# Two mixture-of-experts half-steps around differential attention on four batches

A Trainium2 kernel in raw Bass, and a series of changes to it. Each change is traced through the code, then its result is given.

Each of two expert passes layer-normalises x on the vector and gpsimd engines, routes every token to two experts, and scatters the rows through gpsimd into per-expert regions of the DRAM tensor `rows`. The `experts` sections then take 128-row slots through a ring of 8: sync loads a slot, the tensor engine runs the two expert matmuls with scalar and vector helping between PSUM banks, and gpsimd scatters the outputs to `results`. Between the passes, `merge` adds the weighted results back and `attention` runs for each batch. Every engine has its own program of Python loops and `Fori` loops, and only counted semaphores order one engine against another. `Steps` orders dependent instructions within the vector and gpsimd programs by counting `dve_step` and `pool_step`.

## The inputs

The reference program's inputs, by name, type and shape:

~~~text
L0_attn_x: float32 [4, 1024, 128]
L0_attn_w_q12: float32 [128, 256]
L0_attn_w_k12: float32 [128, 256]
L0_attn_w_v: float32 [128, 128]
L0_attn_lambda_q1: float32 [128]
L0_attn_lambda_k1: float32 [128]
L0_attn_lambda_q2: float32 [128]
L0_attn_lambda_k2: float32 [128]
L0_ffn_Wr: float32 [8, 128]
L0_ffn_br: float32 [8]
L0_ffn_W1: float32 [8, 512, 128]
L0_ffn_b1: float32 [8, 512]
L0_ffn_W2: float32 [8, 128, 512]
L0_ffn_b2: float32 [8, 128]
L0_ffn_gamma: float32 [128]
L0_ffn_beta: float32 [128]
~~~

## The kernel

This version passes the check below. Parts that the changes do not touch are left out, as marked.

~~~python
import concourse.bass as bass
from concourse import mybir
from contextlib import ExitStack
F32 = mybir.dt.float32
F32R = mybir.dt.float32r
I32 = mybir.dt.int32
ALU = mybir.AluOpType
ACT = mybir.ActivationFunctionType
AX_X = mybir.AxisListType.X
P = 128
class Steps:
    def __init__(self, eng, sem):
        self.eng, self.sem, self.start, self.n = eng, sem, 0, 0
    def begin(self, start):
        self.start, self.n = start, 0
    def then(self, ins):
        ins.then_inc(self.sem, 1)
        self.n += 1
        self.eng.wait_ge(self.sem, self.start + self.n)
def macaron_kernel(nc, x_in, w_q12, w_k12, w_v, lq1, lk1, lq2, lk2, Wr, br, W1, b1, W2, b2, gamma, beta, out):
    BATCHES, S, D = x_in.shape
    E, F, _ = W1.shape
    TB = S // P
    NT = BATCHES * TB
    N = BATCHES * S
    FC = F // P
    PAIRS = 2 * TB
    REGION = N + P
    ROW = D + 1
    SLOTS = -(-(2 * N // P + E - 1) // 8) * 8
    RING = 8
    LAPS = SLOTS // RING
    EPS = 1e-5
    SCALE = float(D) ** -0.25
    LAMBDA_INIT = 0.8
    OUT_GAIN = (1.0 - LAMBDA_INIT) ** -2
    QG = 4
    assert D == P and S == TB * P and F % P == 0 and SLOTS % RING == 0 and TB % QG == 0
    assert SLOTS - 2 * N // P <= 8
    rows = nc.dram_tensor("rows", [E * REGION + P, ROW], F32).ap()
    results = nc.dram_tensor("results", [2 * N, D], F32).ap()
    ctx = ExitStack()
    with ctx:
        def sb(name, cols, dt=F32, parts=P):
            return ctx.enter_context(nc.sbuf_tensor(name, [parts, cols], dt))
        def sem(name):
            return ctx.enter_context(nc.semaphore(name))
        banks = ctx.enter_context(nc.psum_tensor("banks", [P, 8 * 512], F32))
        def bank(i, a=0, b=512):
            return banks[:, i * 512 + a:i * 512 + b]
# ... lines 51 to 71 left out
        G = E * TB
# ... lines 73 to 85 left out
        xh, xl = sb("xh", 2 * P, F32R), sb("xl", 2 * P, F32R)
        zb = sb("zb", PAIRS * D)
        xn = sb("xn", TB * D)
        xnh, xnl = sb("xnh", S, F32R), sb("xnl", S, F32R)
# ... lines 90 to 94 left out
        dT = scratch[:, 4 * S:4 * S + TB * QG * P]
        at = [0]
        def lent(n):
            at[0] += n
            return scratch[:, at[0] - n:at[0]]
        xt, hs, hT, ys = lent(RING * ROW), lent(2 * F), lent(2 * F), lent(RING * D)
        cmp1, cmp2 = lent(E * NT)[0:1, :], lent(SLOTS * E)[0:1, :]
        eidf, offf, roff = (lent(SLOTS)[0:1, :] for _ in range(3))
# ... lines 103 to 109 left out
        (x_loaded, w_loaded, small_loaded, masks_made, pool_step, dve_step, wT_ps, w_half, w1_sb, w2_sb, wr_ps,
         lam_in, lam_ps, lam_exp, ln_stats, ln_rstd, rows_ready, rows_copied, tgtT_ps, tgtT_sb, logits_ps,
         gap_ready, gap_exp, cnt_ready, prefix_ps, slots_ready, table_ready, pads_sent,
         xT_ps, xh_ready, xl_ready, h_ps, h_sb, hT_ps, hT_sb, y_ps, y_sb,
         z_used, xn_ready, xnT_ps, xnh_ready, xnl_ready, proj_ps, projh_ready, projl_ready,
         v_ps, v_sb, s_ps, nb_ready, p_ready, diff_ready, dT_ps, dT_sb, oT_ps, oT_sb, o_ps, ob_ready,
         ss_ready, so_ready, x_done, stored) = (sem(n) for n in (
            "x_loaded", "w_loaded", "small_loaded", "masks_made", "pool_step", "dve_step", "wT_ps", "w_half",
            "w1_sb", "w2_sb", "wr_ps", "lam_in", "lam_ps", "lam_exp", "ln_stats", "ln_rstd", "rows_ready",
            "rows_copied", "tgtT_ps", "tgtT_sb", "logits_ps", "gap_ready", "gap_exp", "cnt_ready",
            "prefix_ps", "slots_ready", "table_ready", "pads_sent", "xT_ps", "xh_ready",
# ... lines 121 to 123 left out
            "ob_ready", "ss_ready", "so_ready", "x_done", "stored"))
        xt_loaded = [sem(f"xt_loaded{r}") for r in range(RING)]
        rows_sent = [sem(f"rows_sent{par}") for par in range(2)]
        went_by = sem("went_by")
        z_loaded = [sem(f"z_loaded{h}") for h in range(2)]
        y_sent = [sem(f"y_sent{r}") for r in range(RING)]
        def cols(t, i, n):
            return t[:, i * n:(i + 1) * n] if isinstance(i, int) else t[:, bass.ds(i * n, n)]
        x_v = x_in.rearrange("b (p j) d -> b p (j d)", p=P)
        out_v = out.rearrange("b (p j) d -> b p (j d)", p=P)
        results_v = results.rearrange("(b p j) d -> b p (j d)", p=P, b=BATCHES)
        rowbuf_v = rowbuf[:, :].rearrange("p (a j k r) -> p a j k r", a=2, j=TB, k=2)
        dest_v = dest[:, :].rearrange("p (t k) -> p t k", k=2)
        slot_v = slot[:, :].rearrange("p (a j k) -> p a j k", a=2, k=2)
        xt_v = xt.rearrange("p (r c) -> p r c", r=RING)
        def by_expert(t):
            return t[:, :].rearrange("p (e t) -> p e t", e=E)
        def by_tile(t):
            return t[:, :].rearrange("p (e t) -> p t e", e=E)
        def over_experts(t):
            return t[:, :].unsqueeze(2).broadcast_to([P, TB, E])
        def over_tiles(t):
            return t[:, :].unsqueeze(2).broadcast_to([P, E, TB])
        N_SMALL = 13
        def wait_apart(eng, *waits):
            for sem, v in waits:
                eng.wait_ge(sem, v)
            eng.sem_inc(went_by, 1)
        block = ctx.enter_context(nc.Block())
        @block.sync
        def _(sp):
            for b in range(BATCHES):
                sp.dma_start(x[:, b * TB * D:(b + 1) * TB * D], x_v[b]).then_inc(x_loaded, 16)
            sp.dma_start(raw2.rearrange("d (e f) -> d e f", e=E), W2.rearrange("e d f -> d e f")).then_inc(w_loaded, 16)
            def experts(p):
                if p == 0:
                    sp.wait_ge(masks_made, 1)
                    sp.dma_start(rows[E * REGION:, :], padrows[:, :]).then_inc(pads_sent, 16)
                sp.wait_ge(table_ready, p + 1)
                for e in range(E):
                    at = sp.value_load(carry_i[0:1, e:e + 1], min_val=0, max_val=E * REGION)
                    sp.dma_start(rows[bass.ds(at, P), :], padrows[:, :]).then_inc(pads_sent, 16)
                sp.wait_ge(pads_sent, 16 * (1 + E * (p + 1)))
                for par in range(2):
                    sp.wait_ge(rows_sent[par], 16 * PAIRS * BATCHES // 2 * (p + 1))
                def load(lap, r, again):
                    s = lap * RING + r
                    at = sp.value_load(row_of[0:1, bass.ds(s, 1)], min_val=0, max_val=E * REGION)
                    if again:
                        wait_apart(sp, (xT_ps, SLOTS * p + s - RING + 1))
                        wait_apart(sp, (y_sent[r], 16 * (LAPS * p + lap)))
                    sp.dma_start(xt[:, r * ROW:(r + 1) * ROW], rows[bass.ds(at, P), :]).then_inc(xt_loaded[r], 16)
                for r in range(RING):
                    load(0, r, p > 0)
                with sp.Fori(1, LAPS) as lap:
                    for r in range(RING):
                        load(lap, r, True)
                for r in range(RING):
                    sp.wait_ge(y_sent[r], 16 * LAPS * (p + 1))
            def load_results(p, b):
                for h in range(2):
                    n = 2 * (BATCHES * p + b) + h
                    if n >= 2:
                        sp.wait_ge(z_used, n - 1)
                    c = slice(h * TB * D, (h + 1) * TB * D)
                    sp.dma_start(zb[:, c], results_v[b][:, c]).then_inc(z_loaded[h], 16)
            experts(0)
            for b in range(BATCHES):
                load_results(0, b)
            experts(1)
            for b in range(BATCHES):
                load_results(1, b)
                if b:
                    sp.wait_ge(x_done, b)
                    sp.dma_start(out_v[b - 1], x[:, (b - 1) * TB * D:b * TB * D]).then_inc(stored, 16)
            sp.wait_ge(x_done, BATCHES)
            sp.dma_start(out_v[BATCHES - 1], x[:, (BATCHES - 1) * TB * D:]).then_inc(stored, 16)
            sp.wait_ge(stored, 16 * BATCHES)
        @block.gpsimd
        def _(pool):
# ... lines 204 to 211 left out
            pool.iota(dest[:, :], [[2 * S, BATCHES], [2, TB], [1, 2]], base=0, channel_multiplier=2 * TB)
            pool.iota(base[:, :], [[REGION, E]], base=0, channel_multiplier=0, allow_small_or_imprecise_dtypes=True)
            pool.iota(first[:, :], [[-1, E], [0, TB]], base=E, channel_multiplier=0, allow_small_or_imprecise_dtypes=True)
            pool.iota(tile128[:, :], [[P, NT]], base=0, channel_multiplier=0, allow_small_or_imprecise_dtypes=True)
            steps.then(pool.iota(sidx[:, :], [[1, SLOTS]], base=0, channel_multiplier=0, allow_small_or_imprecise_dtypes=True))
            pool.affine_select(out=ident[:, :], in_=ident[:, :], compare_op=ALU.not_equal, fill=1.0, base=0,
                               pattern=[[-1, P]], channel_multiplier=1)
# ... lines 219 to 224 left out
            def rstd(n):
                wait_apart(pool, (ln_stats, n + 1))
                steps.then(pool.tensor_scalar(rs[:, :], mv[:, :].rearrange("p (j c) -> p j c", c=2)[:, :, 1], EPS, 0.0, ALU.add, ALU.add))
                pool.tensor_tensor(rs[:, :], rs[:, :], nhalf[:, :], ALU.pow).then_inc(ln_rstd, 1)
            def scatter(p, b, par):
                wait_apart(pool, (slots_ready, BATCHES * p + b + 1), (rows_copied, BATCHES * p + b + 1))
                for j in range(TB):
                    for k in range(2):
                        pool.indirect_dma_start(rows, bass.IndirectOffsetOnAxis(slot_v[:, par, j, k:k + 1], 0),
                                                rowbuf_v[:, par, j, k, :], None).then_inc(rows_sent[par], 16)
            def experts(p):
                def send(lap, r):
                    wait_apart(pool, (y_sb, SLOTS * p + lap * RING + r + 1))
                    pool.indirect_dma_start(results, bass.IndirectOffsetOnAxis(xt_v[:, r, D:ROW].bitcast(I32), 0),
                                            ys[:, r * D:(r + 1) * D], None, bounds_check=2 * N - 1,
                                            oob_is_err=False).then_inc(y_sent[r], 16)
                with pool.Fori(0, LAPS) as lap:
                    for r in range(RING):
                        send(lap, r)
            def attention(b):
                for g in range(TB // QG):
                    wait_apart(pool, (ss_ready, (TB // QG) * b + g + 1))
                    part = slice(g * QG, (g + 1) * QG)
                    steps.then(pool.tensor_scalar(so[:, part], ss[:, part], OUT_GAIN / D, OUT_GAIN * EPS, ALU.mult, ALU.add))
                    pool.tensor_tensor(so[:, part], so[:, part], nhalf[:, 0:QG], ALU.pow).then_inc(so_ready, 1)
            with pool.Fori(0, BATCHES // 2) as half:
                for par in range(2):
                    b = half * 2 + par
                    steps.begin(2 + b)
                    rstd(b)
                    scatter(0, b, par)
            experts(0)
            with pool.Fori(0, BATCHES // 2) as half:
                for par in range(2):
                    b = half * 2 + par
                    steps.begin(2 + BATCHES + 5 * b)
                    rstd(BATCHES + 3 * b)
                    rstd(BATCHES + 3 * b + 1)
# ... lines 263 to 265 left out
            experts(1)
            with pool.Fori(0, BATCHES) as b:
                steps.begin(2 + 6 * BATCHES + b)
                rstd(4 * BATCHES + b)
        @block.scalar
        def _(act):
# ... lines 272 to 283 left out
            def setup():
                for g in range(E):
                    act.wait_ge(wT_ps, 2 * g + 1)
                    act.activation(w1h[:, g * F:(g + 1) * F], bank(g % 2), ACT.Copy).then_inc(w_half, 1)
                    act.wait_ge(wT_ps, 2 * g + 2)
                    act.activation(w2T[:, g * F:(g + 1) * F], bank(2 + g % 2), ACT.Copy).then_inc(w2_sb, 1)
                act.wait_ge(lam_ps, 1)
                act.activation(lame[:, :], bank(5, 0, 2), ACT.Exp).then_inc(lam_exp, 1)
            def route(p, b, par):
                a = BATCHES * p + b
                act.wait_ge(rows_ready, a + 1)
                rb = rowbuf_v[:, par, :, 0, 0:D]
                act.activation(rowbuf_v[:, par, :, 1, 0:D], rb, ACT.Copy)
                act.activation(cols(tgt, b, TB * D).rearrange("p (j d) -> p j d", j=TB), rb, ACT.Copy).then_inc(rows_copied, 1)
                for i in range(2):
                    act.wait_ge(tgtT_ps, 2 * a + i + 1)
                    act.activation(tgtT[:, i * 512:(i + 1) * 512], bank(6 + i), ACT.Copy).then_inc(tgtT_sb, 1)
                act.wait_ge(gap_ready, a + 1)
                act.activation(ex[:, :], ex[:, :], ACT.Exp).then_inc(gap_exp, 1)
            def experts(p):
                def xh_part(s, u):
                    g = SLOTS * p + s
                    act.wait_ge(xT_ps, g + 1)
                    if p or not isinstance(s, int) or s >= 2:
                        act.wait_ge(h_ps, g - 1)
                    act.activation(xh[:, (u % 2) * P:(u % 2 + 1) * P], bank(u % 2, 0, P), ACT.Copy).then_inc(xh_ready, 1)
                def h_copy(s, u):
                    g, k = SLOTS * p + s, u % 2
                    act.wait_ge(h_ps, g + 1)
                    if p or not isinstance(s, int) or s >= 2:
                        act.wait_ge(hT_ps, g - 1)
                    act.activation(hs[:, k * F:(k + 1) * F], bank(2 + k), ACT.Copy).then_inc(h_sb, 1)
                xh_part(0, 0)
                for s in range(2):
                    xh_part(s + 1, s + 1)
                    h_copy(s, s)
                with act.Fori(1, SLOTS // 2 - 1) as i:
                    for u in range(2):
                        xh_part(i * 2 + u + 1, u + 1)
# ... lines 323 to 326 left out
            def attention(b):
# ... lines 328 to 336 left out
                def dT_copy(i):
                    act.wait_ge(dT_ps, TB * b + i + 1)
                    if i % QG == 0 and i:
                        act.wait_ge(oT_ps, (TB // QG) * b + i // QG)
                    act.activation(dT.rearrange("p (k q) -> p k q", k=TB)[:, :, (i % QG) * P:(i % QG + 1) * P],
                                   banks[:, 4 * 512:6 * 512].rearrange("p (k q) -> p k q", k=TB), ACT.Copy).then_inc(dT_sb, 1)
                def o_copy(g):
                    act.wait_ge(oT_ps, (TB // QG) * b + g + 1)
                    act.activation(oT[:, :], bank(6), ACT.Copy).then_inc(oT_sb, 1)
                def squares(g):
                    act.wait_ge(ob_ready, (TB // QG) * b + g + 1)
                    for q in range(QG):
                        i = g * QG + q
                        ins = act.activation(sq[:, i * D:(i + 1) * D], ob[:, q * D:(q + 1) * D], ACT.Square, accum_out=ss[:, i:i + 1])
                    ins.then_inc(ss_ready, 1)
# ... lines 352 to 368 left out
            setup()
            with act.Fori(0, BATCHES // 2) as half:
                for par in range(2):
                    route(0, half * 2 + par, par)
            experts(0)
            with act.Fori(0, BATCHES // 2) as half:
                for par in range(2):
                    attention(half * 2 + par)
                    route(1, half * 2 + par, par)
            experts(1)
        @block.tensor
        def _(pe):
            def three(o, ah, al, bh, bl, start=True, stop=True):
                pe.matmul(o, ah, bh, start=start, stop=False)
                pe.matmul(o, ah, bl, start=False, stop=False)
                return pe.matmul(o, al, bh, start=False, stop=stop)
            def setup():
                pe.wait_ge(masks_made, 1)
                pe.wait_ge(w_loaded, 32)
                for g in range(E):
                    if g >= 2:
                        pe.wait_ge(w1_sb, g - 1)
                        pe.wait_ge(w2_sb, g - 1)
                    for c in range(FC):
                        k = g * FC + c
                        ins = pe.transpose(bank(g % 2, c * P, (c + 1) * P), raw1[:, k * D:(k + 1) * D], ident[:, :])
                    ins.then_inc(wT_ps, 1)
                    for c in range(FC):
                        k = g * FC + c
                        ins = pe.transpose(bank(2 + g % 2, c * P, (c + 1) * P), raw2[:, k * P:(k + 1) * P], ident[:, :])
                    ins.then_inc(wT_ps, 1)
                pe.wait_ge(small_loaded, 16 * N_SMALL)
                pe.transpose(bank(4, 0, E), wr[:, :], ident[0:E, 0:E])
                pe.transpose(bank(4, E, E + E * FC), b1r, ident[0:E * FC, 0:E * FC]).then_inc(wr_ps, 1)
                pe.wait_ge(lam_in, 1)
                pe.matmul(bank(5, 0, 2), ones[:, :], lamp[:, :], start=True, stop=True).then_inc(lam_ps, 1)
            def route(p, b, par):
                a = BATCHES * p + b
                pe.wait_ge(rows_ready, a + 1)
                if p == 0:
                    if isinstance(b, int) and b == 0:
                        pass
                for i in range(2):
                    for j in range(4):
                        ins = pe.transpose(bank(6 + i, j * P, (j + 1) * P), rowbuf_v[:, par, 4 * i + j, 0, 0:D], ident[:, :])
                    ins.then_inc(tgtT_ps, 1)
                pe.wait_ge(tgtT_sb, 2 * a + 2)
                lo = bank(7, 0, G).rearrange("p (e t) -> p e t", e=E)
                for j in range(TB):
                    ins = pe.matmul(lo[:, :, j], tgtT[:, j * P:(j + 1) * P], wrT[:, :], start=True, stop=True)
                ins.then_inc(logits_ps, 1)
                pe.wait_ge(cnt_ready, a + 1)
                pe.matmul(bank(6, 0, G), upper[:, :], cnt[:, :], start=True, stop=True)
                pe.matmul(bank(6, G, 2 * G), ones[:, :], cnt[:, :], start=True, stop=True).then_inc(prefix_ps, 1)
            def experts(p):
                def later(s, n):
                    return p > 0 or not isinstance(s, int) or s >= n
                def turn_x(s, u):
                    g, r = SLOTS * p + s, u % RING
                    lap = s // RING if isinstance(s, int) else s_lap[0] + u // RING
                    pe.wait_ge(xt_loaded[r], 16 * (LAPS * p + lap + 1))
                    if later(s, 2):
                        pe.wait_ge(xl_ready, g - 1)
                    pe.transpose(bank(u % 2, 0, P), xt_v[:, r, 0:D], ident[:, :]).then_inc(xT_ps, 1)
                def first(s, u):
                    g, k = SLOTS * p + s, u % 2
                    e = pe.value_load(expert_of[0:1, bass.ds(s, 1)], min_val=0, max_val=E - 1)
                    pe.wait_ge(xl_ready, g + 1)
                    if later(s, 2):
                        pe.wait_ge(h_sb, g - 1)
                    three(bank(2 + k), xh[:, k * P:(k + 1) * P], xl[:, k * P:(k + 1) * P],
                          w1h[:, bass.ds(e * F, F)], w1l[:, bass.ds(e * F, F)]).then_inc(h_ps, 1)
                def turn_h(s, u):
                    g, k = SLOTS * p + s, u % 2
# ... lines 443 to 448 left out
                def second(s, u):
                    g, k = SLOTS * p + s, u % 2
                    e = pe.value_load(expert_of[0:1, bass.ds(s, 1)], min_val=0, max_val=E - 1)
                    pe.wait_ge(hT_sb, g + 1)
                    if later(s, 2):
                        pe.wait_ge(y_sb, g - 1)
                    for c in range(FC):
                        ins = pe.matmul(bank(6 + k, 0, D), hT[:, k * F + c * P:k * F + (c + 1) * P],
                                        w2T[:, bass.ds(e * F + c * D, D)], start=(c == 0), stop=(c == FC - 1))
                    ins.then_inc(y_ps, 1)
                def step(s, u):
                    known = isinstance(s, int)
                    if not known or s + 2 < SLOTS:
                        turn_x(s + 2, u + 2)
                    if not known or 0 <= s + 1 < SLOTS:
                        first(s + 1, u + 1)
                    if not known or 0 <= s < SLOTS:
                        turn_h(s, u)
                    if not known or s >= 1:
                        second(s - 1, u - 1)
                s_lap = [0]
                for s in range(-2, 3):
                    step(s, s)
                with pe.Fori(0, LAPS - 1) as lap:
                    s_lap[0] = lap
                    for u in range(3, RING + 3):
                        step(lap * RING + u, u)
                for s in range((LAPS - 1) * RING + 3, SLOTS + 1):
                    step(s, s)
            def attention(b):
# ... lines 479 to 504 left out
                def turn(i):
                    pe.wait_ge(diff_ready, TB * b + i + 1)
                    if i:
                        pe.wait_ge(dT_sb, TB * b + i)
                    else:
                        pe.wait_ge(v_sb, 2 * b + 2)
                    for k in range(TB):
                        ins = pe.transpose(bank(4 + k // 4, (k % 4) * P, (k % 4 + 1) * P), p1[i % 2][:, k * P:(k + 1) * P], ident[:, :])
                    ins.then_inc(dT_ps, 1)
                def values(g):
                    pe.wait_ge(dT_sb, TB * b + (g + 1) * QG)
                    for k in range(TB):
                        ins = pe.matmul(bank(6), v[:, k * D:(k + 1) * D], dT[:, k * QG * P:(k + 1) * QG * P],
                                        start=(k == 0), stop=(k == TB - 1))
                    ins.then_inc(oT_ps, 1)
                def turn_back(g):
                    pe.wait_ge(oT_sb, (TB // QG) * b + g + 1)
                    if g:
                        pe.wait_ge(ob_ready, (TB // QG) * b + g)
                    for q in range(QG):
                        ins = pe.transpose(bank(7, q * P, (q + 1) * P), oT[:, q * P:(q + 1) * P], ident[:, :])
                    ins.then_inc(o_ps, 1)
# ... lines 527 to 534 left out
                        turn_back(0)
                turn(TB - 1)
                values(1)
                turn_back(1)
            setup()
            pe.wait_ge(w1_sb, E)
            pe.wait_ge(w2_sb, E)
            with pe.Fori(0, BATCHES // 2) as half:
                for par in range(2):
                    route(0, half * 2 + par, par)
            pe.wait_ge(table_ready, 1)
            experts(0)
            with pe.Fori(0, BATCHES // 2) as half:
                for par in range(2):
                    attention(half * 2 + par)
                    route(1, half * 2 + par, par)
            pe.wait_ge(table_ready, 2)
            experts(1)
        @block.vector
        def _(dve):
            steps = Steps(dve, dve_step)
            ROUTE, MERGE, ATT = 27, 7, 40
            def setup():
                dve.wait_ge(masks_made, 1)
                for g in range(E):
                    dve.wait_ge(w_half, g + 1)
                    dve.tensor_tensor(w1l[:, g * F:(g + 1) * F], bank(g % 2), w1h[:, g * F:(g + 1) * F].bitcast(F32),
                                      ALU.subtract).then_inc(w1_sb, 1)
                dve.wait_ge(wr_ps, 1)
                dve.tensor_copy(wrT[:, :], bank(4, 0, E))
                dve.tensor_copy(b1c[:, :], bank(4, E, E + E * FC))
                dve.tensor_copy(by_expert(brt), over_tiles(brb))
                dve.tensor_copy(carry[:, :], base[:, :])
                dve.tensor_copy(qkwh[:, :], qkw[:, :])
                dve.tensor_copy(wvh[:, :], wv[:, :])
                dve.tensor_scalar(gammab[:, :], gammab[:, :], 0.5, None, ALU.mult)
                dve.tensor_scalar(betab[:, :], betab[:, :], 0.5, None, ALU.mult)
                dve.tensor_tensor(lamp[:, 0:1], lamv[:, 0:1], lamv[:, 1:2], ALU.mult)
                steps.then(dve.tensor_tensor(lamp[:, 1:2], lamv[:, 2:3], lamv[:, 3:4], ALU.mult))
                dve.tensor_tensor(qkwl[:, :], qkw[:, :], qkwh[:, :].bitcast(F32), ALU.subtract).then_inc(lam_in, 1)
                dve.tensor_tensor(wvl[:, :], wv[:, :], wvh[:, :].bitcast(F32), ALU.subtract)
                dve.wait_ge(lam_exp, 1)
                steps.then(dve.tensor_tensor(nlam[:, :], lame[:, 1:2], lame[:, 0:1], ALU.subtract))
                steps.then(dve.tensor_scalar(nlam[:, :], nlam[:, :], -LAMBDA_INIT, None, ALU.add))
            def stats(src, n):
                for j in range(TB):
                    ins = dve.bn_stats(st[:, j * 6:(j + 1) * 6], src(j))
                ins.then_inc(dve_step, 1)
                steps.n += 1
                wait_apart(dve, (dve_step, steps.start + steps.n))
                for j in range(TB):
                    ins = dve.bn_aggr(mv[:, j * 2:(j + 1) * 2], st[:, j * 6:(j + 1) * 6])
                ins.then_inc(ln_stats, 1)
                dve.wait_ge(ln_rstd, n + 1)
            def normalise(dst, src):
                for j in range(TB):
                    ins = dve.tensor_scalar(dst(j), src(j), mv[:, 2 * j:2 * j + 1], rs[:, j:j + 1], ALU.subtract, ALU.mult)
                return ins
            def route(p, b, half, par, n):
                a = BATCHES * p + b
                wait_apart(dve, (dve_step, steps.start + steps.n))
                stats(lambda j: cols(x, b * TB + j, D), n)
                if p or not isinstance(b, int):
                    pass
                dve.wait_ge(rows_sent[par], 16 * PAIRS * (BATCHES // 2 * p + half))
                normalise(lambda j: rowbuf_v[:, par, j, 0, 0:D], lambda j: cols(x, b * TB + j, D))
                dve.tensor_copy(rowbuf_v[:, par, :, :, D].bitcast(I32),
                                (dest_v[:, bass.ds(b * TB, TB), :])).then_inc(rows_ready, 1)
                dve.wait_ge(logits_ps, a + 1)
                steps.then(dve.tensor_tensor(lg[:, :], bank(7, 0, G), brt[:, :], ALU.add))
                for m, oh in ((m1, oh1), (m2, oh2)):
                    steps.then(dve.tensor_reduce(m[:, :], by_tile(lg), AX_X, ALU.max))
                    steps.then(dve.tensor_tensor(by_tile(eq), by_tile(lg), over_experts(m), ALU.is_equal))
                    steps.then(dve.tensor_tensor(eq[:, :], eq[:, :], first[:, :], ALU.mult))
                    steps.then(dve.tensor_reduce(kk[:, :], by_tile(eq), AX_X, ALU.max))
                    steps.then(dve.tensor_tensor(by_tile(oh), by_tile(eq), over_experts(kk), ALU.is_equal))
                    if oh is oh1:
                        steps.then(dve.scalar_tensor_tensor(lg[:, :], oh1[:, :], -3.0e38, lg[:, :], ALU.mult, ALU.add))
                dve.tensor_tensor(cnt[:, :], oh1[:, :], oh2[:, :], ALU.add).then_inc(cnt_ready, 1)
                dve.tensor_tensor(ex[:, :], m2[:, :], m1[:, :], ALU.subtract).then_inc(gap_ready, 1)
                dve.wait_ge(gap_exp, a + 1)
                steps.then(dve.tensor_scalar(den[:, :], ex[:, :], 1.0, None, ALU.add))
                w = cols(wts, b, 2 * TB).rearrange("p (t k) -> p t k", k=2)
                steps.then(dve.reciprocal(den[:, :], den[:, :]))
                dve.tensor_copy(w[:, :, 0], den[:, :])
                dve.tensor_tensor(w[:, :, 1], ex[:, :], den[:, :], ALU.mult)
                dve.wait_ge(prefix_ps, a + 1)
                steps.then(dve.tensor_tensor_scan(run[:, :], segm[:, :], bank(6, G, 2 * G), 0.0, ALU.mult, ALU.add))
                steps.then(dve.tensor_tensor(pos[:, :], run[:, :], bank(6, G, 2 * G), ALU.subtract))
                steps.then(dve.tensor_tensor(pos[:, :], pos[:, :], bank(6, 0, G), ALU.add))
                steps.then(dve.tensor_tensor(by_expert(pos), by_expert(pos), over_tiles(carry), ALU.add))
                steps.then(dve.tensor_tensor(carry[:, :], carry[:, :], by_expert(run)[:, :, TB - 1], ALU.add))
                sv = slotf[:, :].rearrange("p (t k) -> p t k", k=2)
                for k, oh in enumerate((oh1, oh2)):
                    steps.then(dve.tensor_tensor(eq[:, :], oh[:, :], pos[:, :], ALU.mult))
                    steps.then(dve.tensor_reduce(sv[:, :, k], by_tile(eq), AX_X, ALU.add))
                dve.tensor_copy(slot[:, par * 2 * TB:(par + 1) * 2 * TB], slotf[:, :]).then_inc(slots_ready, 1)
            def table():
                dve.tensor_copy(carry_i[:, :], carry[:, :])
                steps.then(dve.tensor_tensor(carry[:, :], carry[:, :], base[:, :], ALU.subtract))
                c1 = cmp1[:, :].rearrange("p (e t) -> p e t", e=E)
                steps.then(dve.tensor_tensor(c1, carry[0:1, :].unsqueeze(2).broadcast_to([1, E, NT]),
                                             tile128[:, :].unsqueeze(1).broadcast_to([1, E, NT]), ALU.is_gt))
                steps.then(dve.tensor_reduce(ntile[:, :], c1, AX_X, ALU.add))
                steps.then(dve.tensor_tensor_scan(tend[:, :], onesE[:, :], ntile[:, :], 0.0, ALU.mult, ALU.add))
                c2 = cmp2[:, :].rearrange("p (s e) -> p s e", e=E)
                steps.then(dve.tensor_tensor(c2, sidx[:, :].unsqueeze(2).broadcast_to([1, SLOTS, E]),
                                             tend[:, :].unsqueeze(1).broadcast_to([1, SLOTS, E]), ALU.is_ge))
                steps.then(dve.tensor_reduce(eidf[:, :], c2, AX_X, ALU.add))
                steps.then(dve.tensor_tensor(c2, c2, ntile[:, :].unsqueeze(1).broadcast_to([1, SLOTS, E]), ALU.mult))
                steps.then(dve.tensor_reduce(offf[:, :], c2, AX_X, ALU.add))
                steps.then(dve.tensor_tensor(offf[:, :], sidx[:, :], offf[:, :], ALU.subtract))
                steps.then(dve.tensor_scalar(offf[:, :], offf[:, :], float(P), None, ALU.mult))
                steps.then(dve.scalar_tensor_tensor(roff[:, :], eidf[:, :], float(REGION), offf[:, :], ALU.mult, ALU.add))
                dve.tensor_scalar(row_of[:, :], roff[:, :], float(E * REGION), None, ALU.min)
                steps.then(dve.tensor_scalar(expert_of[:, :], eidf[:, :], float(E - 1), None, ALU.min))
                dve.tensor_copy(carry[:, :], base[:, :]).then_inc(table_ready, 1)
            TABLE = 12
            def experts(p):
                def later(s, n):
                    return p > 0 or not isinstance(s, int) or s >= n
                def x_rest(s, u):
                    g, k = SLOTS * p + s, u % 2
                    dve.wait_ge(xh_ready, g + 1)
                    dve.tensor_tensor(xl[:, k * P:(k + 1) * P], bank(k, 0, P), xh[:, k * P:(k + 1) * P].bitcast(F32),
                                      ALU.subtract).then_inc(xl_ready, 1)
                def relu(s, u):
                    g, k = SLOTS * p + s, u % 2
                    e = dve.value_load(expert_of[0:1, bass.ds(s, 1)], min_val=0, max_val=E - 1)
                    dve.wait_ge(hT_ps, g + 1)
                    if later(s, 2):
                        dve.wait_ge(y_ps, g - 1)
                    for c in range(FC):
                        ins = dve.tensor_scalar(hT[:, k * F + c * P:k * F + (c + 1) * P], bank(4 + k, c * P, (c + 1) * P),
                                                b1c[:, bass.ds(e * FC + c, 1)], 0.0, ALU.add, ALU.max)
                    ins.then_inc(hT_sb, 1)
                def add_b2(s, u):
                    g, k, r = SLOTS * p + s, u % 2, u % RING
                    lap = s // RING if isinstance(s, int) else s_lap[0] + u // RING
                    e = dve.value_load(expert_of[0:1, bass.ds(s, 1)], min_val=0, max_val=E - 1)
                    dve.wait_ge(y_ps, g + 1)
                    if later(s, RING):
                        dve.wait_ge(y_sent[r], 16 * (LAPS * p + lap))
                    dve.tensor_tensor(ys[:, r * D:(r + 1) * D], bank(6 + k, 0, D), b2b[:, bass.ds(e * D, D)], ALU.add).then_inc(y_sb, 1)
                def step(s, u):
                    known = isinstance(s, int)
                    if not known or s + 2 < SLOTS:
                        x_rest(s + 2, u + 2)
                    if not known or 0 <= s < SLOTS:
                        relu(s, u)
                    if not known or s >= 1:
                        add_b2(s - 1, u - 1)
                s_lap = [0]
                for s in range(-2, 3):
                    step(s, s)
                with dve.Fori(0, LAPS - 1) as lap:
                    s_lap[0] = lap
                    for u in range(3, RING + 3):
                        step(lap * RING + u, u)
                for s in range((LAPS - 1) * RING + 3, SLOTS + 1):
                    step(s, s)
            def merge(p, b, par, n):
                def z(j, k):
                    at = 2 * j + k
                    return zb[:, at * D:(at + 1) * D]
                def r(j):
                    return xn[:, j * D:(j + 1) * D]
                def w(j, k):
                    return cols(wts, (b * TB + j) * 2 + k, 1)
                for h in range(2):
                    dve.wait_ge(z_loaded[h], 16 * (BATCHES * p + b + 1))
                    js = range(h * TB // 2, (h + 1) * TB // 2)
                    for j in js:
                        ins = dve.scalar_tensor_tensor(r(j), z(j, 0), w(j, 0), cols(tgt, b * TB + j, D), ALU.mult, ALU.add)
                    steps.then(ins)
                    for j in js:
                        ins = dve.scalar_tensor_tensor(r(j), z(j, 1), w(j, 1), r(j), ALU.mult, ALU.add)
# ... lines 712 to 720 left out
                if p:
                    ins.then_inc(x_done, 1)
                    dve.wait_ge(x_done, b + 1)
                else:
                    steps.then(ins)
            def attention(b, n):
# ... lines 727 to 737 left out
                def maxima(i):
                    for m in range(2):
                        c = slice(2 * i + m, 2 * i + m + 1)
                        dve.wait_ge(s_ps, 2 * (TB * b + i) + m + 1)
                        steps.then(dve.tensor_reduce(mx[:, c], banks[:, 2 * m * 512:(2 * m + 2) * 512], AX_X, ALU.max))
                        dve.tensor_scalar(nb[:, c], mx[:, c], -SCALE, None, ALU.mult).then_inc(nb_ready, 1)
                def difference(i):
                    c = slice(i, i + 1)
                    dve.wait_ge(p_ready, 2 * (TB * b + i) + 2)
                    dve.reciprocal(r1[:, c], l1[:, c])
                    steps.then(dve.reciprocal(r2[:, c], l2[:, c]))
                    steps.then(dve.tensor_scalar(cc[:, c], l1[:, c], r2[:, c], nlam[:, 0:1], ALU.mult, ALU.mult))
                    dve.scalar_tensor_tensor(p1[i % 2], p2[i % 2], cc[:, c], p1[i % 2], ALU.mult, ALU.add).then_inc(diff_ready, 1)
                def scale_values(g):
                    dve.wait_ge(o_ps, (TB // QG) * b + g + 1)
                    for q in range(QG):
                        i = g * QG + q
                        ins = dve.tensor_scalar(ob[:, q * D:(q + 1) * D], bank(7, q * P, (q + 1) * P), r1[:, i:i + 1], None, ALU.mult)
                    ins.then_inc(ob_ready, 1)
                def add_values(g):
                    dve.wait_ge(so_ready, (TB // QG) * b + g + 1)
                    for q in range(QG):
                        i = g * QG + q
                        xi = cols(x, b * TB + i, D)
                        ins = dve.scalar_tensor_tensor(xi, ob[:, q * D:(q + 1) * D], so[:, i:i + 1], xi, ALU.mult, ALU.add)
                    steps.then(ins)
                for i in range(TB):
                    maxima(i)
                    if i:
                        difference(i - 1)
                    if i == QG + 1:
                        scale_values(0)
                    if i == QG + 2:
                        add_values(0)
                difference(TB - 1)
                scale_values(1)
                add_values(1)
            def body(start, want, *parts):
                steps.begin(start)
                for f, args in parts:
                    f(*args)
                assert steps.n == want, steps.n
            setup()
            at = steps.n
            dve.wait_ge(x_loaded, 16 * BATCHES)
            R_, M_, A_ = 24, 7, 35
            with dve.Fori(0, BATCHES // 2) as half:
                for par in range(2):
                    b = half * 2 + par
                    steps.begin(at + b * R_)
                    if par or True:
                        pass
                    route(0, b, half, par, b)
                    assert steps.n == R_, steps.n
            at += BATCHES * R_
            steps.begin(at)
            table()
            at += TABLE
            assert steps.n == TABLE, steps.n
            experts(0)
            with dve.Fori(0, BATCHES // 2) as half:
                for par in range(2):
                    b = half * 2 + par
                    steps.begin(at + b * (M_ + A_ + R_))
                    merge(0, b, par, BATCHES + 3 * b)
                    assert steps.n == M_, steps.n
                    attention(b, BATCHES + 3 * b + 1)
                    assert steps.n == M_ + A_, steps.n
                    route(1, b, half, par, BATCHES + 3 * b + 2)
            at += BATCHES * (M_ + A_ + R_)
            steps.begin(at)
            table()
            at += TABLE
            experts(1)
            with dve.Fori(0, BATCHES // 2) as half:
                for par in range(2):
                    b = half * 2 + par
                    steps.begin(at + b * (M_ - 1))
                    merge(1, b, par, 4 * BATCHES + b)
_INS = ['L0_attn_x', 'L0_attn_w_q12', 'L0_attn_w_k12', 'L0_attn_w_v', 'L0_attn_lambda_q1', 'L0_attn_lambda_k1',
        'L0_attn_lambda_q2', 'L0_attn_lambda_k2', 'L0_ffn_Wr', 'L0_ffn_br', 'L0_ffn_W1', 'L0_ffn_b1', 'L0_ffn_W2',
        'L0_ffn_b2', 'L0_ffn_gamma', 'L0_ffn_beta']
_OUTS = [((4, 1024, 128), 'float32')]
def kernel(**inputs):
    import numpy as _np
    import concourse.bacc as _bacc
    from concourse import mybir as _mybir
    from concourse.bass_utils import run_bass_kernel_spmd as _run
    nc = _bacc.Bacc("TRN2", target_bir_lowering=False, num_devices=1)
    arrays, args = {}, []
    for name in _INS:
        a = _np.ascontiguousarray(inputs[name])
        arrays[f"in_{name}_dram"] = a
        args.append(nc.dram_tensor(f"in_{name}_dram", a.shape, _mybir.dt.from_np(a.dtype), kind="ExternalInput").ap())
    for i, (shape, dtype) in enumerate(_OUTS):
        dt = _mybir.dt.from_np(_np.dtype(dtype))
        args.append(nc.dram_tensor(f"out_{i}_dram", shape, dt, kind="ExternalOutput").ap())
    macaron_kernel(nc, *args)
    r = _run(nc, [arrays], core_ids=[0])
    return r.results[0]["out_0_dram"]
~~~

## The check

Each version is built for the chip and then run in the instruction-level simulator with its race detector on. The run must end, and the outputs must be finite and agree with the reference within bounds. A version can fail by a data race (a PSUM bank conflict among them), a semaphore race, a deadlock, NaN or inf, wrong values, a read of memory that it has not written, or a refusal by the build. The simulator fills memory that was never written with NaN and refuses most reads of bytes that still belong to an earlier tile.

## Change 1, to the kernel above

~~~diff
--- before.py
+++ after.py
@@ -594,12 +594,11 @@
                 a = BATCHES * p + b
                 wait_apart(dve, (dve_step, steps.start + steps.n))
                 stats(lambda j: cols(x, b * TB + j, D), n)
-                if p or not isinstance(b, int):
-                    pass
-                dve.wait_ge(rows_sent[par], 16 * PAIRS * (BATCHES // 2 * p + half))
+                if not isinstance(half, int) or half:
+                    dve.wait_ge(rows_sent[par], 16 * PAIRS * (BATCHES // 2 * p + half))
                 normalise(lambda j: rowbuf_v[:, par, j, 0, 0:D], lambda j: cols(x, b * TB + j, D))
                 dve.tensor_copy(rowbuf_v[:, par, :, :, D].bitcast(I32),
-                                (dest_v[:, bass.ds(b * TB, TB), :])).then_inc(rows_ready, 1)
+                                dest_v[:, b * TB:(b + 1) * TB, :] if isinstance(b, int) else dest_v[:, bass.ds(b * TB, TB), :]).then_inc(rows_ready, 1)
                 dve.wait_ge(logits_ps, a + 1)
                 steps.then(dve.tensor_tensor(lg[:, :], bank(7, 0, G), brt[:, :], ALU.add))
                 for m, oh in ((m1, oh1), (m2, oh2)):
@@ -685,9 +684,9 @@
                     if not known or s >= 1:
                         add_b2(s - 1, u - 1)
                 s_lap = [0]
-                for s in range(-2, 3):
+                for s in range(-2, RING + 3):
                     step(s, s)
-                with dve.Fori(0, LAPS - 1) as lap:
+                with dve.Fori(1, LAPS - 1) as lap:
                     s_lap[0] = lap
                     for u in range(3, RING + 3):
                         step(lap * RING + u, u)
~~~

The vector engine's `route` now emits its `rows_sent[par]` wait under a condition on `half` and picks the `dest_v` slice by the type of `b`, while its `experts` writes out one more lap of steps before a loop starting at 1. Two things are to be checked: whether each half of `rowbuf` is rewritten only after its scatters finish, and whether every slot gets each step exactly once, in order.

In both routing passes `half` is the variable of `dve.Fori(0, BATCHES // 2)`, so `not isinstance(half, int)` is true and every batch issues the wait; `b = half * 2 + par` is no integer, so the `bass.ds` arm is taken. `scatter` issues PAIRS = 16 DMAs of 16 counts each, 256 per batch. The targets are 0 and 256 in the first pass, 512 and 768 in the second: exactly the earlier scatters from that half. A batch's own scatters need its `slots_ready`, raised later, so they cannot fill the count. `normalise` writes `rowbuf` behind the wait.

`2 * N // P` is 64 and each token picks two experts, so the assertions leave SLOTS = 72 and LAPS = 9. The written-out steps are s = -2 to 10, laps 1 to 7 give 11 to 66, and the closing range gives 67 to 72. Thus `x_rest`, `relu` and `add_b2` each meet slots 0 to 71 once, ascending. First-pass slots 2 to 7 lose a `y_sent` wait whose target was 0; slot 8 still waits for 16 on `y_sent[0]`, the send from slot 0.

Verdict: it passes the check.

Result: the version passed the check.

## Change 2, to the kernel above

~~~diff
--- before.py
+++ after.py
@@ -781,14 +781,10 @@
             at = steps.n
             dve.wait_ge(x_loaded, 16 * BATCHES)
             R_, M_, A_ = 24, 7, 35
-            with dve.Fori(0, BATCHES // 2) as half:
-                for par in range(2):
-                    b = half * 2 + par
-                    steps.begin(at + b * R_)
-                    if par or True:
-                        pass
-                    route(0, b, half, par, b)
-                    assert steps.n == R_, steps.n
+            for b in range(BATCHES):
+                steps.begin(at + b * R_)
+                route(0, b, b // 2, b % 2, b)
+                assert steps.n == R_, steps.n
             at += BATCHES * R_
             steps.begin(at)
             table()
~~~

The vector engine's first routing pass, a runtime loop over `half` with two parities inside, becomes a Python loop over all batches that passes `b // 2` and `b % 2` to `route`. Two things are to be checked: whether the `dve_step` targets computed from `at + b * R_` match the increments issued, and whether each batch's `rows_sent[par]` wait covers the earlier scatters from its half of `rowbuf`.

`setup` calls `steps.then` three times, so `at` is 3. One `route` counts 1 step in `stats`, 1 for the logits, 6 and 5 for the two maxima, 2 for `den`, 5 from `run` to `carry`, and 4 for the two slots: 24, which is `R_`. The Python loop therefore starts at 3, 27, 51 and 75, and each opening `wait_apart` asks for exactly what the earlier batches issued. `table()` still begins at 99.

`b // 2` and `b % 2` give `half`, `par` = (0,0), (0,1), (1,0), (1,1), the order of the former loop. gpsimd adds 16 * 16 = 256 to `rows_sent[par]` per batch. Batches 0 and 1 wait for 0 and are the first to write their halves. Batches 2 and 3 wait for 256, all the scatters of batches 0 and 1. Those were issued after `rows_copied`, so the scalar engine's reads are done too, and the earlier `logits_ps` wait covers the tensor engine's transposes. With integer `b`, `cols` takes plain slices and `bass.ds(b * TB, TB)` starts at 0, 8, 16 and 24.

Verdict: it passes the check.

Result: the version passed the check.

## Change 3, on top of change 2

~~~diff
--- before.py
+++ after.py
@@ -405,9 +405,6 @@
             def route(p, b, par):
                 a = BATCHES * p + b
                 pe.wait_ge(rows_ready, a + 1)
-                if p == 0:
-                    if isinstance(b, int) and b == 0:
-                        pass
                 for i in range(2):
                     for j in range(4):
                         ins = pe.transpose(bank(6 + i, j * P, (j + 1) * P), rowbuf_v[:, par, 4 * i + j, 0, 0:D], ident[:, :])
@@ -553,7 +550,6 @@
         @block.vector
         def _(dve):
             steps = Steps(dve, dve_step)
-            ROUTE, MERGE, ATT = 27, 7, 40
             def setup():
                 dve.wait_ge(masks_made, 1)
                 for g in range(E):
@@ -594,12 +590,11 @@
                 a = BATCHES * p + b
                 wait_apart(dve, (dve_step, steps.start + steps.n))
                 stats(lambda j: cols(x, b * TB + j, D), n)
-                if p or not isinstance(b, int):
-                    pass
-                dve.wait_ge(rows_sent[par], 16 * PAIRS * (BATCHES // 2 * p + half))
+                if not isinstance(half, int) or half:
+                    dve.wait_ge(rows_sent[par], 16 * PAIRS * (BATCHES // 2 * p + half))
                 normalise(lambda j: rowbuf_v[:, par, j, 0, 0:D], lambda j: cols(x, b * TB + j, D))
                 dve.tensor_copy(rowbuf_v[:, par, :, :, D].bitcast(I32),
-                                (dest_v[:, bass.ds(b * TB, TB), :])).then_inc(rows_ready, 1)
+                                dest_v[:, b * TB:(b + 1) * TB, :] if isinstance(b, int) else dest_v[:, bass.ds(b * TB, TB), :]).then_inc(rows_ready, 1)
                 dve.wait_ge(logits_ps, a + 1)
                 steps.then(dve.tensor_tensor(lg[:, :], bank(7, 0, G), brt[:, :], ALU.add))
                 for m, oh in ((m1, oh1), (m2, oh2)):
@@ -685,9 +680,9 @@
                     if not known or s >= 1:
                         add_b2(s - 1, u - 1)
                 s_lap = [0]
-                for s in range(-2, 3):
+                for s in range(-2, RING + 3):
                     step(s, s)
-                with dve.Fori(0, LAPS - 1) as lap:
+                with dve.Fori(1, LAPS - 1) as lap:
                     s_lap[0] = lap
                     for u in range(3, RING + 3):
                         step(lap * RING + u, u)
@@ -772,11 +767,6 @@
                 difference(TB - 1)
                 scale_values(1)
                 add_values(1)
-            def body(start, want, *parts):
-                steps.begin(start)
-                for f, args in parts:
-                    f(*args)
-                assert steps.n == want, steps.n
             setup()
             at = steps.n
             dve.wait_ge(x_loaded, 16 * BATCHES)
~~~

The change removes unused names and empty branches, makes the vector engine's `rows_sent[par]` wait and `dest_v` slice depend on whether `half` and `b` are integers, and writes out another lap of its `experts` steps. Two things are to be checked: whether every rewrite of `rowbuf` follows the scatters that read it, and whether the written-out steps and the loop from 1 cover each slot once.

In the first pass the version it starts from calls `route(0, b, b // 2, b % 2, b)`, so `half` is an integer. Batches 0 and 1 have `half` = 0 and skip the wait; each is the first writer of its half, and its scatters wait for a `slots_ready` raised later. Batches 2 and 3 wait for 16 * 16 = 256, the 16 scatters of batch 0 and of batch 1 in turn. In the second pass `half` is a `Fori` variable, so the wait is always issued, with 512 and then 768. The integer slice `b * TB:(b + 1) * TB` names the same eight tiles as `bass.ds`.

With `2 * N // P` = 64 and E = 8, the formula for SLOTS gives SLOTS = 72 and LAPS = 9. Written-out steps cover s = -2 to 10, laps 1 to 7 cover 11 to 66, the tail 67 to 72, so each slot 0 to 71 gets `x_rest`, `relu` and `add_b2` once. In the first pass `later(s, RING)` drops `y_sent` waits only below slot 8, where nothing was sent before from that part of `ys`. Slot 8 computes `lap` 1 and waits for 16; the second pass starts from 144.

Verdict: it passes the check.

Result: the version passed the check.
